# A change to a kernel

A Trainium2 kernel in raw Bass. Each change is traced through the code before it is run; then its result is given, and at the end why.

## The inputs

From the reference program:

~~~python
kernel_name = 'mk_hybrid_d2_jaxref_r8_2926e0'
~~~

The reference program's inputs, by name, type and shape:

~~~text
L0_attn_a_x: float32 [1, 2048, 128]
L0_attn_a_w_qkv: float32 [384, 128]
L0_attn_a_w_out: float32 [128, 128]
L0_attn_a_q_norm_w: float32 [8]
L0_attn_a_k_norm_w: float32 [8]
L0_attn_b_W_qk: float32 [128, 256]
L0_attn_b_b_qk: float32 [256]
L0_attn_b_W_v: float32 [128, 256]
L0_attn_b_b_v: float32 [256]
L0_attn_b_W_g: float32 [128, 256]
L0_attn_b_b_g: float32 [256]
L0_attn_b_W_o: float32 [256, 128]
L0_attn_b_b_o: float32 [128]
L0_ffn_Win: float32 [128, 64]
L0_ffn_bin_: float32 [64]
L0_ffn_W1: float32 [64, 16]
L0_ffn_b1: float32 [64, 16]
L0_ffn_W2: float32 [64, 16]
L0_ffn_b2: float32 [64]
L0_ffn_Wout: float32 [64, 128]
L0_ffn_bout: float32 [128]
L1_attn_a_W_qkv: float32 [384, 128]
L1_attn_a_W_out: float32 [128, 128]
L1_attn_b_time_decay: float32 [128]
L1_attn_b_time_first: float32 [128]
L1_attn_b_time_mix_k: float32 [1, 1, 128]
L1_attn_b_time_mix_v: float32 [1, 1, 128]
L1_attn_b_time_mix_r: float32 [1, 1, 128]
L1_attn_b_Wk: float32 [128, 128]
L1_attn_b_Wv: float32 [128, 128]
L1_attn_b_Wr: float32 [128, 128]
L1_attn_b_Wo: float32 [128, 128]
L1_ffn_ln1_w: float32 [128]
L1_ffn_ln1_b: float32 [128]
L1_ffn_ln2_w: float32 [128]
L1_ffn_ln2_b: float32 [128]
L1_ffn_conv_w: float32 [128, 1, 3]
L1_ffn_attn_w: float32 [128, 384]
L1_ffn_proj_w: float32 [128, 128]
L1_ffn_router_w: float32 [128, 4]
L1_ffn_expert_wv: float32 [4, 128, 1024]
L1_ffn_expert_proj: float32 [4, 512, 128]
~~~

## The kernel

This version passes the check below. Parts that the changes do not touch are left out, as marked.

~~~python
import numpy as np
import concourse.bass as bass
from concourse import mybir
from contextlib import ExitStack
F32 = mybir.dt.float32
BF16 = mybir.dt.bfloat16
ACT = mybir.ActivationFunctionType
ALU = mybir.AluOpType
AX = mybir.AxisListType
T, C, H = 2048, 128, 16
P = 128
NT = T // P
D = C // H
BANK = 512
QC = BANK // P
NQ = T // BANK
# ... lines 17 to 19 left out
SHIFT = 2
VD = 16
HG = 4
# ... lines 23 to 27 left out
    def __init__(self, sem):
        self.sem, self.sent = sem, 0
    def at(self, n):
        return n + self.sent if self.sent else n
    def done(self, n):
        self.sent += n
class Kernel:
    def __init__(self, nc, ctx):
        self.nc, self.ctx, self.counters, self.count = nc, ctx, {}, 0
    def counter(self, name):
        if name not in self.counters:
            self.counters[name] = Counter(self.ctx.enter_context(self.nc.semaphore(name)))
        return self.counters[name]
    def sb(self, name, shape, dtype=F32, ctx=None):
        self.count += 1
        return (ctx or self.ctx).enter_context(self.nc.sbuf_tensor(f"{name}_{self.count}", shape, dtype))
    def ps(self, name, shape, ctx, dtype=F32):
        self.count += 1
        return ctx.enter_context(self.nc.psum_tensor(f"{name}_{self.count}", shape, dtype))
class Chain:
    def __init__(self, eng, counter):
        self.eng, self.counter, self.n = eng, counter, 0
    def __call__(self, ins):
        self.n += 1
        ins.then_inc(self.counter.sem, 1)
        self.eng.wait_ge(self.counter.sem, self.counter.at(self.n))
def bcast(ap, axis, n):
    a = ap.unsqueeze(axis)
    shape = list(a.shape)
    shape[axis] = n
    return a.broadcast_to(shape)
# ... lines 59 to 75 left out
    for sig in stored:
# ... lines 77 to 81 left out
        tp = k.ps("weight_t", [P, BANK], ctx)
        loaded, turned, kept = k.counter("loaded"), k.counter("weights_turned"), k.counter("weights_kept")
# ... lines 84 to 96 left out
            def _(sp):
                with nc.allow_non_contiguous_dma(reason="per-channel vectors"):
                    for dst, src in plain:
                        sp.dma_start(dst, src).then_inc(loaded.sem, 16)
                sp.wait_ge(loaded.sem, loaded.at(16 * len(plain)))
            @block.tensor
            def _(pe):
                pe.wait_ge(loaded.sem, loaded.at(16 * len(plain)))
                for b in range(QC):
                    ins = nc.tensor.transpose(tp[:, b * P:(b + 1) * P], w["raw"][:, b, :], w["ident"][:])
                ins.then_inc(turned.sem, 1)
            @block.scalar
            def _(act):
                act.wait_ge(turned.sem, turned.at(1))
                nc.scalar.copy(w["wT"][:, 0:QC, :].rearrange("p a b -> p (a b)"), tp[:]).then_inc(kept.sem, 1)
            @block.vector
            def _(dve):
                dve.wait_ge(loaded.sem, loaded.at(16 * len(plain)))
                nc.vector.memset(w["mask_row"][:, 0:BANK - P], 0.0).then_inc(kept.sem, 1)
                nc.vector.tensor_copy(w["mask_row"][:, BANK - P:BANK], maskf[:]).then_inc(kept.sem, 1)
                nc.vector.tensor_copy(w["ident16"][:], w["ident"][:]).then_inc(kept.sem, 1)
# ... lines 118 to 161 left out
        at = slice(half * M0, half * M0 + M0)
# ... lines 163 to 171 left out
class RowStats:
    def __init__(self, k, w, src):
        self.nc, self.src, self.raw, self.mv = k.nc, src, w["row_stats"], w["row_mv"]
        self.read, self.ready = k.counter("row_stats_read"), k.counter("row_stats_ready")
# ... lines 176 to 195 left out
    def done(self):
        self.read.done(NQ)
        self.ready.done(NQ)
def load_roots(k, w):
    k.nc.scalar.sqrt(w["root"][:], w["mask_row"][:, 0:1])
class Norm:
    def __init__(self, k, w, src, dst, dst_t, banks, ctx, affine=None, order=tuple(range(NQ)), known=True, twice=False, conv=None, eps=1e-5):
        self.k, self.nc, self.w, self.src, self.dst, self.dst_t = k, k.nc, w, src, dst, dst_t
        self.banks, self.affine, self.order, self.known, self.twice, self.conv, self.eps = banks, affine, order, known, twice, conv, eps
        self.raw, self.mv = w["row_stats"], w["row_mv"]
        self.N = 2 if twice else 1
        self.std, self.rstd, self.shift = (k.sb("ln_" + n, [P, self.N, NT], F32, ctx) for n in ("std", "rstd", "shift"))
        self.step, self.var_ready, self.std_ready, self.scale_ready = (k.counter("ln_" + n) for n in ("step", "var", "std", "scale"))
        self.dve_rows, self.act_rows, self.turned, self.kept = (k.counter("ln_" + n) for n in ("dve_rows", "act_rows", "turned", "kept"))
        self.conv_step, self.convolved, self.first_out = k.counter("conv_step"), k.counter("convolved"), k.counter("first_norm")
        self.conv_steps = 0
    def dve(self, dve, between=None, hook=None):
        nc, mv, std, rstd = self.nc, self.mv, self.std, self.rstd
        chain = Chain(dve, self.step)
# ... lines 215 to 221 left out
        ins = nc.vector.tensor_scalar(std[:, 0], mv[:, :, 1], self.eps, None, ALU.add)
# ... lines 223 to 237 left out
        self.steps = chain.n
# ... lines 239 to 262 left out
    def convolve(self, dve, q):
        nc, at, cw = self.nc, q * BANK, self.w["conv_w"]
        chain = Chain(dve, self.conv_step)
        chain.n = 2 * q
        here = self.conv[:, at:at + BANK]
        dve.wait_ge(self.kept.sem, self.kept.at(q + 1))
# ... lines 269 to 277 left out
    def turn(self, pe, n):
        q = self.order[n]
        pe.wait_ge(self.dve_rows.sem, self.dve_rows.at(n + 1))
        pe.wait_ge(self.act_rows.sem, self.act_rows.at(n + 1))
        for i in range(QC):
            ins = self.nc.tensor.transpose(self.banks[n][:, i * P:(i + 1) * P], self.dst[:, QC * q + i, :], self.w["ident"][:])
        ins.then_inc(self.turned.sem, 1)
    def wait(self, eng, n):
        sig = self.kept if self.conv is None else self.convolved
        eng.wait_ge(sig.sem, sig.at(n + 1))
    def wait_read(self, eng):
        for sig in (self.dve_rows, self.act_rows):
            eng.wait_ge(sig.sem, sig.at(NQ))
    def done(self):
        self.step.done(self.steps)
        for sig in (self.var_ready, self.std_ready, self.scale_ready):
            sig.done(1)
        for sig in (self.dve_rows, self.act_rows, self.turned, self.kept):
            sig.done(NQ)
        if self.conv is not None:
            self.conv_step.done(2 * NQ)
            self.convolved.done(NQ)
        if self.twice:
            self.first_out.done(NQ)
def transpose_stage(k, jobs, ident):
    nc = k.nc
    with ExitStack() as ctx:
        tp = k.ps("turn", [P, 4, BANK], ctx)
        turned, kept = k.counter("turned"), k.counter("turn_kept")
        units = [(src, dst, q) for src, dst in jobs for q in range(src.shape[1] // QC)]
        with nc.Block() as block:
            @block.tensor
            def _(pe):
                for n, (src, dst, q) in enumerate(units):
                    if n >= 4:
                        pe.wait_ge(kept.sem, kept.at(n - 3))
                    for i in range(QC):
                        ins = nc.tensor.transpose(tp[:, n % 4, i * P:(i + 1) * P], src[:, QC * q + i, :], ident[:])
                    ins.then_inc(turned.sem, 1)
            @block.scalar
            def _(act):
                for n, (src, dst, q) in enumerate(units):
                    act.wait_ge(turned.sem, turned.at(n + 1))
                    nc.scalar.copy(dst[:, q * BANK:(q + 1) * BANK], tp[:, n % 4, :]).then_inc(kept.sem, 1)
        turned.done(len(units))
        kept.done(len(units))
def output_stage(k, w, pairs, x, turns=(), norm=None):
    nc = k.nc
    with ExitStack() as ctx:
        src_t = [k.sb(f"turned{n}", [P, T], F32, ctx) for n in range(len(pairs))]
        tp = k.ps("turn", [P, 4, BANK], ctx)
        out = k.ps("project", [P, 4, BANK], ctx)
        turned, kept = k.counter("turned"), k.counter("turn_kept")
        ready, used = k.counter("projected"), k.counter("project_kept")
        stats = RowStats(k, w, x)
        NP = len(pairs)
        units = [(pairs[m][0][:, QC * q:QC * q + QC, :], src_t[m][:, q * BANK:(q + 1) * BANK]) for q in range(NQ) for m in range(NP)]
        units += turns
        with nc.Block() as block:
            @block.tensor
            def _(pe):
                def turn(n):
                    if n >= 4:
                        pe.wait_ge(kept.sem, kept.at(n - 3))
                    if norm and n % NP == 0:
                        pe.wait_ge(norm.scaled.sem, norm.scaled.at(n // NP + 1))
                    for i in range(QC):
                        ins = nc.tensor.transpose(tp[:, n % 4, i * P:(i + 1) * P], units[n][0][:, i, :], w["ident"][:])
                    ins.then_inc(turned.sem, 1)
                def project(q):
                    pe.wait_ge(kept.sem, kept.at((q + 1) * NP))
                    for i in range(QC * q, QC * q + QC):
                        s = i - QC * q
                        for m in range(NP):
                            ins = nc.tensor.matmul(out[:, q, s * C:(s + 1) * C], src_t[m][:, i * P:(i + 1) * P], pairs[m][1],
                                                   start=m == 0, stop=m == NP - 1)
                    ins.then_inc(ready.sem, 1)
                for q in range(NQ):
                    for n in range(q * NP, q * NP + NP):
                        turn(n)
                    if q > 0:
                        project(q - 1)
                for n in range(NQ * NP, len(units)):
                    turn(n)
                project(NQ - 1)
            @block.scalar
            def _(act):
                if norm:
                    norm.act(act)
                for n, (_, dst) in enumerate(units):
                    act.wait_ge(turned.sem, turned.at(n + 1))
                    nc.scalar.copy(dst, tp[:, n % 4, :]).then_inc(kept.sem, 1)
                load_roots(k, w)
            @block.vector
            def _(dve):
                if norm:
                    norm.dve(dve)
                for q in range(NQ):
                    dve.wait_ge(ready.sem, ready.at(q + 1))
                    tiles = x[:, QC * q:QC * q + QC, :]
                    nc.vector.tensor_tensor(tiles, out[:, q, :].rearrange("p (i c) -> p i c", c=C), tiles, ALU.add).then_inc(used.sem, 1)
                    stats.follow(dve, q, used)
        turned.done(len(units))
        kept.done(len(units))
        ready.done(NQ)
        used.done(NQ)
# ... lines 384 to 431 stand in the diff
    half = D // 2
    BANKS = 4
    units = [(job, i) for i in range(NT) for job in jobs]
    NU = len(jobs) * QC
    normed = mode == "norm"
    biased = jobs[0][2] is not None
    with ExitStack() as ctx:
        rest = k.sb("parts_rest", [P, 2, 2, BANK], F32, ctx)
        work = k.sb("rope_work", [P, QC, 2 * C], F32, ctx)
        out = [k.ps(f"project{n}", [P, BANK], ctx) for n in range(BANKS)]
        tp = [k.ps(f"turned_qk{n}", [P, 2, BANK], ctx) for n in range(2)]
        norm = Norm(k, w, banks=[tp[n // 2][:, n % 2, :] for n in range(NQ)], ctx=ctx, **norm)
        loaded = k.counter("rest_loaded")
        projected, evacuated = k.counter("qkv_projected"), k.counter("qkv_evacuated")
        ready, turned = k.counter("qk_ready"), k.counter("qk_turned")
        first_cut, rested, second_cut, last_cut = (k.counter("part_" + n) for n in ("first", "rest", "second", "last"))
        step = k.counter("qk_step")
        stored = parts_stored(k)
# ... lines 450 to 457 left out
        counts = []
        def tiles(c):
# ... lines 460 to 462 left out
        def load_rows(eng, c):
            eng.wait_ge(stored[c].sem, stored[c].at(NS))
            cols = slice(c * BANK, (c + 1) * BANK)
            load_k(eng, rows[1], parts_dram[1], 0, range(PARTS), cols, begun[c])
            load_q(eng, rows[0], parts_dram[0], 0, range(PARTS), cols, begun[c])
        with nc.Block() as block:
            @block.tensor
            def _(pe):
                def project(c):
                    norm.wait(pe, c)
                    for n in range(NU * c, NU * c + NU):
                        (chunks, _, _), i = units[n]
                        if n >= BANKS:
                            pe.wait_ge(evacuated.sem, evacuated.at(n + 1 - BANKS))
                        width = chunks[0][1].shape[-1]
                        for m, (x_t, wgt) in enumerate(chunks):
                            ins = nc.tensor.matmul(out[n % BANKS][:, 0:width], x_t[:, i * P:(i + 1) * P], wgt,
                                                   start=(m == 0), stop=(m == len(chunks) - 1))
                        ins.then_inc(projected.sem, 1)
                def turn(c):
                    pe.wait_ge(ready.sem, ready.at(c + 1))
                    if c == 1:
                        norm.wait(pe, NQ - 1)
                    if c >= 2:
                        pe.wait_ge(rested.sem, rested.at(c - 1))
                    for s in range(2):
                        for i in range(QC):
                            ins = nc.tensor.transpose(tp[c % 2][:, s, i * P:(i + 1) * P], qkv[:, QC * c + i, s * C:(s + 1) * C], w["ident"][:])
                    ins.then_inc(turned.sem, 1)
# ... lines 492 to 502 left out
            def _(act):
                def evacuate(c):
                    for u in range(NU * c, NU * c + NU):
                        (_, dst, _), i = units[u]
                        act.wait_ge(projected.sem, projected.at(u + 1))
                        nc.scalar.copy(dst[:, i, :], out[u % BANKS][:, 0:dst.shape[-1]]).then_inc(evacuated.sem, 1)
                def square(c):
# ... lines 510 to 512 left out
                    nc.scalar.activation(sq[:], qkv[:, tiles(c), 0:2 * C], ACT.Square).then_inc(squared.sem, 1)
# ... lines 514 to 525 left out
                for n in range(NQ):
                    act.wait_ge(turned.sem, turned.at(n + 1))
                    if n >= 2:
                        act.wait_ge(stored[n - 2].sem, stored[n - 2].at(NS))
                    nc.scalar.copy(turned_sb[:, n % 2, :, 0, :], tp[n % 2][:]).then_inc(first_cut.sem, 1)
# ... lines 531 to 537 left out
                    nc.scalar.copy(turned_sb[:, n % 2, :, 1, :], rest[:, n % 2]).then_inc(second_cut.sem, 1)
# ... lines 539 to 543 left out
            def _(dve):
                chain = Chain(dve, step)
                def rotate(c, last):
                    if c > 0:
                        dve.wait_ge(ready.sem, ready.at(c))
# ... lines 549 to 619 left out
            def _(pool):
                with nc.allow_non_contiguous_dma(reason="per-channel vectors"):
                    for dst, src in loads:
                        pool.dma_start(dst, src).then_inc(loaded.sem, 16)
            @block.sync
            def _(sp):
                if rows:
                    pad_rows(sp, w, *rows, padded)
                for c in range(NQ):
                    sp.wait_ge(last_cut.sem, last_cut.at(c + 1))
                    cols = slice(c * BANK, (c + 1) * BANK)
# ... lines 631 to 640 left out
        for sig in (ready, turned, first_cut, rested, second_cut, last_cut):
            sig.done(NQ)
        for sig in stored:
# ... lines 644 to 650 left out
UNITS = [(g, j if g % 2 == 0 else NQ - 1 - j) for g in range(NG) for j in range(NQ)]
LOAD_STEPS = 10
def attention_plan():
    steps = [(u, kt) for u, (_, j) in enumerate(UNITS) for kt in range(QC * (j + 1))]
# ... lines 655 to 657 left out
    for u, (_, j) in enumerate(UNITS):
# ... lines 659 to 668 left out
    ring, at = [], 0
# ... lines 670 to 695 left out
    counts = []
    with ExitStack() as ctx:
        uq, uk = ([first_rows[n], k.sb(f"group_{what}", [P, HG, T], BF16, ctx)] for n, what in enumerate("qk"))
        probs = k.sb("probs", [P, PSLOTS, 2, BANK], F32, ctx)
        v9 = k.sb("v_ones", [P, NT, H, D + 1], F32, ctx)
# ... lines 701 to 719 left out
        v_cleared, v_ready, acc_cleared = k.counter("v_cleared"), k.counter("v_ready"), k.counter("acc_cleared")
# ... lines 721 to 760 left out
            def _(pool):
                nc.gpsimd.memset(v9[:], 1.0).then_inc(v_cleared.sem, 1)
                for n, t in enumerate(DIAG):
                    for hp in range(2):
                        pool.wait_ge(expd.sem, expd.at(2 * t + hp + 1))
                        tile = probs[:, (2 * t + hp) % PSLOTS, :, 0:P]
                        nc.gpsimd.affine_select(tile, tile, [[0, 2], [1, P]], ALU.is_ge, 0.0, base=0, channel_multiplier=-1).then_inc(cut.sem, 1)
# ... lines 768 to 808 left out
                        last = nc.tensor.transpose(ring[n % RBANKS][:, i * P:(i + 1) * P], ot[:, i * P:(i + 1) * P], w["ident"][:])
# ... lines 810 to 930 left out
        for sig in begun:
            sig.done(NL)
        for sig in padded:
# ... lines 934 to 938 left out
        for sig in shift_in:
# ... lines 940 to 949 left out
        for sig in (v_cleared, v_ready, acc_cleared):
            sig.done(1)
def spline_ffn_stage(k, w, xn_t, x, norm):
    nc = k.nc
    HALF = T // 2
    with ExitStack() as ctx:
# ... lines 956 to 960 left out
        norm = Norm(k, w, banks=[out[:, q, :] for q in range(NQ)], ctx=ctx, order=(0, 2, 1, 3), **norm)
# ... lines 962 to 964 left out
        with nc.Block() as block:
# ... lines 966 to 986 left out
            def _(act):
                norm.act(act)
                for c in range(2):
                    act.wait_ge(fed.sem, fed.at(c + 1))
                    nc.scalar.activation(s2[:, c * BANK:(c + 1) * BANK], sp_in[:, c, :], ACT.Identity,
                                         bias=w["bin"][:, 0:1]).then_inc(s_ready.sem, 1)
                act.wait_ge(s_ready.sem, s_ready.at(2))
                for h in range(INNER):
                    if h >= 4:
                        act.wait_ge(summed.sem, summed.at(h - 3))
                    nc.scalar.activation(knot[:, h % 4, :], s2[:], ACT.Relu, bias=w["b1"][:, h:h + 1],
                                         scale=w["W1"][:, h:h + 1]).then_inc(knots.sem, 1)
                load_roots(k, w)
            @block.gpsimd
            def _(pool):
                norm.wait_read(pool)
                nc.gpsimd.tensor_tensor(x[:], x[:], bcast(w["bout"][:], 1, NT), ALU.add).then_inc(biased.sem, 1)
            @block.vector
            def _(dve):
# ... lines 1006 to 1016 left out
                for q in range(NQ):
                    dve.wait_ge(out_ready.sem, out_ready.at(q + 1))
                    part = x[:, QC * q:QC * q + QC, :]
# ... lines 1020 to 1030 left out
def chunk_stage(k, w, kk, v, q_t, k_t, width, keep, out, inner=True):
# ... lines 1032 to 1036 left out
    with ExitStack() as ctx:
# ... lines 1038 to 1056 left out
        with nc.Block() as block:
# ... lines 1058 to 1132 left out
            def _(dve):
                nc.vector.memset(state[:, 0, :], 0.0).then_inc(u_kept.sem, 1)
                def stage_k(i, slot, first=False):
                    if not first:
                        dve.wait_ge(o_ready.sem, o_ready.at(i - (SLOTS - 1)))
                    nc.vector.tensor_copy(ks[:, slot, :], kk[:, bass.ds(i, 1), :]).then_inc(staged_k.sem, 1)
# ... lines 1139 to 1141 left out
                def body(i, slot, first_two=False, early=False, last=False, ahead=True):
                    par = slot % 2
                    if inner:
                        for b in range(NB):
# ... lines 1146 to 1148 left out
                            nc.vector.tensor_tensor(sm[:, par, b, :].rearrange("p (j t) -> p j t", t=P), st_ps[b][:].rearrange("p (j t) -> p j t", t=P),
                                                    bcast(w["keep_kq"][:], 1, QC), ALU.mult).then_inc(masked.sem, 1)
                    if not last:
# ... lines 1152 to 1154 left out
                        nc.vector.tensor_tensor(state[:, (slot + 1) % SLOTS, :], u_ps[:, 0:VW], keep, ALU.mult).then_inc(u_kept.sem, 1)
# ... lines 1156 to 1165 left out
            def _(act):
# ... lines 1167 to 1171 left out
                def copy_pv(i, first=False):
# ... lines 1173 to 1175 left out
                    nc.scalar.copy(ot[:], pv_ps[:]).then_inc(pv_copied.sem, 1)
                def take_out(i, par):
                    act.wait_ge(o_ready.sem, o_ready.at(i + 1))
                    nc.scalar.copy(out[:, bass.ds(i, 1), :], o_ps[par][:, 0:VW]).then_inc(o_used.sem, 1)
# ... lines 1180 to 1182 left out
                def stage_v(i, slot):
                    nc.scalar.copy(vs[:, slot, :, 0:width], v[:, bass.ds(i, 1), :].rearrange("p o (h e) -> p (o h) e", e=width)).then_inc(staged_v.sem, 1)
# ... lines 1185 to 1197 left out
                    body(slot, slot)
                with act.Fori(1, NT // SLOTS - 1) as n:
                    for slot in range(SLOTS):
                        body(SLOTS * n + slot, slot)
                for slot in range(SLOTS):
                    body(NT - SLOTS + slot, slot, more=False)
        staged.done(NS * NT)
        if not inner:
            staged_k.done(NT)
            staged_v.done(NT)
        if inner:
            spread_act.done(NT)
            cleared.done(1)
            pv_ready.done(NT)
            pv_copied.done(NT)
            s_full.done(NB * NT)
            masked.done(NB * NT)
        o_ready.done(NT)
# ... lines 1216 to 1281 stand in the diff
    ACTU = [(i, 0, min(i * P, LONG)) for i in range(5, NT)]
    DVEU = []
    for i in range(1, NT):
        at = 0 if i < 5 else LONG
        while at < i * P:
            DVEU.append((i, at, min(BANK, i * P - at)))
            at += BANK
    ND = NT // QC
    NA, NV = len(ACTU), ND + len(DVEU)
    DRING = 3
    assert NV % DRING == 0
    OW = 32
    with ExitStack() as ctx:
        qm, km = (k.sb(f"head_{n}", [P, 2, T], BF16, ctx) for n in "qk")
        sm = k.sb("own_scores", [P, 2, T], F32, ctx)
        sa = k.sb("own_positive", [P, 2, T], F32, ctx)
        vh = k.sb("ret_v_head", [P, 2, NT, OW], F32, ctx)
        twice = k.sb("twice_sum", [P, OW], F32, ctx)
        ot = k.sb("own_out_turned", [P, BANK], F32, ctx)
        a_ps = [k.ps(f"abs_act_ps{n}", [P, LONG], ctx) for n in range(2)]
        d_ps = [k.ps(f"abs_dve_ps{n}", [P, BANK], ctx) for n in range(DRING)]
        o_ps = k.ps("own_out_ps", [P, BANK], ctx)
        loaded = [k.counter(f"ret_rows_loaded{n}") for n in range(2)]
        a_full, a_used, d_full, d_used = (k.counter("abs_" + n) for n in ("act_full", "act_used", "dve_full", "dve_used"))
        v_ready, abs_ready = k.counter("ret_v_ready"), k.counter("own_abs_ready")
# ... lines 1307 to 1321 left out
        with nc.Block() as block:
            @block.sync
            def _(sp):
                def body(h, par, first=False):
# ... lines 1326 to 1328 left out
                    for a in range(PARTS):
# ... lines 1330 to 1333 left out
                        sp.dma_start(qm[at, par, :], bcast(q_rows[h, a], 0, PARTS)).then_inc(loaded[par].sem, 16)
# ... lines 1335 to 1342 left out
            def _(pool):
# ... lines 1344 to 1346 left out
                nc.gpsimd.memset(part[:], 0.0).then_inc(cleared.sem, 1)
# ... lines 1348 to 1360 left out
                def body(h, par, first=False):
# ... lines 1362 to 1364 left out
                    nc.gpsimd.tensor_copy(vh[:, par, :, 0:VD], v[:, :, bass.ds(h * VD, VD)]).then_inc(v_ready.sem, 1)
# ... lines 1366 to 1369 left out
                nc.gpsimd.tensor_tensor(x[:], x[:], bcast(w["b_o"][:], 1, NT), ALU.add).then_inc(biased.sem, 1)
# ... lines 1371 to 1377 left out
            def _(pe):
                def own_out(h, par, piece, first=False):
                    if piece == 0:
                        pe.wait_ge(v_ready.sem, v_ready.at(h + 1))
# ... lines 1382 to 1394 left out
                        ins = nc.tensor.transpose(o_ps[:, j * P:(j + 1) * P], ot[:, j * P:(j + 1) * P], w["ident"][:])
                    ins.then_inc(o_turned.sem, 1)
                def body(h, turn, par, first=False, second=False):
                    pe.wait_ge(loaded[par].sem, loaded[par].at(turn * NL + NL))
                    for kind, n in order:
                        if kind == "a":
# ... lines 1401 to 1403 left out
                            i, at, width = ACTU[n]
# ... lines 1405 to 1417 left out
                        else:
                            i, at, width = DVEU[n - ND]
# ... lines 1420 to 1436 left out
            def _(act):
# ... lines 1438 to 1443 left out
                def body(h, par, first=False):
                    for n, (i, at, width) in enumerate(ACTU):
# ... lines 1446 to 1448 left out
                        ps = a_ps[(par * NA + n) % 2][:, 0:width]
# ... lines 1450 to 1457 left out
            def _(dve):
# ... lines 1459 to 1467 left out
                def body(h, par, first=False, first_two=False):
                    for n in range(NV):
# ... lines 1470 to 1476 left out
                        else:
                            i, at, width = DVEU[n - ND]
# ... lines 1479 to 1506 left out
class HeadNorm:
    def __init__(self, k, w, part, diag, ret, gate, ctx):
        self.k, self.part, self.diag, self.ret, self.gate = k, part, diag, ret, gate
        self.den = k.sb("ret_den", [P, NT, H], F32, ctx)
        self.sq = k.sb("ret_sq", [P, NT, H * VD], F32, ctx)
        self.ms = k.sb("ret_ms", [P, NT, H], F32, ctx)
        self.step, self.squared, self.ms_ready, self.std_ready, self.scaled = (
            k.counter("ret_" + n) for n in ("step", "squared", "ms", "std", "scaled"))
    def act(self, act):
        nc, ms = self.k.nc, self.ms
        nc.scalar.activation(self.sq[:], self.ret[:], ACT.Square).then_inc(self.squared.sem, 1)
        act.wait_ge(self.ms_ready.sem, self.ms_ready.at(1))
        nc.scalar.sqrt(ms[:], ms[:]).then_inc(self.std_ready.sem, 1)
    def dve(self, dve):
        nc, den, ms, sq = self.k.nc, self.den, self.ms, self.sq
        chain = Chain(dve, self.step)
# ... lines 1523 to 1539 left out
        self.steps = chain.n
    def done(self):
        self.step.done(self.steps)
        for sig in (self.squared, self.ms_ready, self.std_ready):
            sig.done(1)
        self.scaled.done(NQ)
def rwkv_stage(k, w, xn_t, x, norm):
    nc = k.nc
    with ExitStack() as ctx:
# ... lines 1549 to 1552 left out
        num = k.sb("wkv_num", [P, T + 1], F32, ctx)
        den = k.sb("wkv_den", [P, T + 1], F32, ctx)
        grow, add, e1, e2, gap, top, low, seed, ln_low, sig, y_t = (
            k.sb(n, [P, T], F32, ctx) for n in ("carry_factor", "new_factor", "past_factor", "own_factor", "own_gap", "wkv_top",
                                                "wkv_low", "low_seed", "low_ln", "receptance", "rwkv_t"))
        kp, vp = (k.ps(n, [P, NQ, BANK], ctx) for n in ("key_ps", "value_ps"))
        norm = Norm(k, w, banks=[vp[:, q, :] for q in range(NQ)], ctx=ctx, **norm)
        stats = RowStats(k, w, x)
        step, act_step = k.counter("rwkv_step"), k.counter("rwkv_act_step")
# ... lines 1562 to 1564 left out
        low_ready, seeded, sig_ready, y_ready, projected, added = (
            k.counter("rwkv_" + n) for n in ("low", "seeded", "sig", "y", "projected", "added"))
        counts, act_counts = [], []
# ... lines 1568 to 1571 left out
        with nc.Block() as block:
            @block.tensor
            def _(pe):
                def project(n, q, out, fed):
                    at = q * BANK
                    nc.tensor.matmul(out[:, q, :], wa[:, n, :], xn_t[:, at:at + BANK], start=True, stop=False)
                    lag = 1 if q == 0 else 0
                    nc.tensor.matmul(out[:, q, lag:], wb[:, n, :], xn_t[:, at + lag - 1:at + BANK - 1], start=False, stop=True).then_inc(fed.sem, 1)
# ... lines 1580 to 1595 left out
                        ins = nc.tensor.matmul(vp[:, q, i * P:(i + 1) * P], y_t[:, (QC * q + i) * P:(QC * q + i + 1) * P], w["wT"][:, 11, :],
                                               start=True, stop=True)
# ... lines 1598 to 1601 left out
                nc.scalar.activation(wa[:, 0, :], w["wT"][:, 8, :], ACT.Copy, scale=w["mix"][:, 0:1]).then_inc(wa_ready.sem, 1)
# ... lines 1603 to 1605 left out
                    nc.scalar.activation(wa[:, n, :], w["wT"][:, 8 + n, :], ACT.Copy, scale=w["mix"][:, n:n + 1]).then_inc(wa_ready.sem, 1)
# ... lines 1607 to 1625 left out
            def _(dve):
# ... lines 1627 to 1656 left out
                def add_out(q):
                    dve.wait_ge(projected.sem, projected.at(q + 1))
                    tiles = x[:, QC * q:QC * q + QC, :]
# ... lines 1660 to 1664 left out
                        nc.vector.tensor_scalar(wb[:, n, :], w["wT"][:, 8 + n, :], om[:, n:n + 1], None, ALU.mult).then_inc(wb_ready.sem, 1)
# ... lines 1666 to 1692 left out
def experts_stage(k, w, h_t, y, x, norm):
    nc = k.nc
    NF = DFF // P
    with ExitStack() as ctx:
# ... lines 1697 to 1706 left out
        norm = Norm(k, w, banks=[t[:] for t in gp + vp], ctx=ctx, **norm)
        stats = RowStats(k, w, x)
        routed, step, added = k.counter("routed"), k.counter("route_step"), k.counter("moe_added")
        upped, gated, hid_ready, downed, out_used = (k.counter("expert_" + n) for n in ("up", "gate", "hidden", "down", "used"))
        counts = []
        with nc.Block() as block:
# ... lines 1713 to 1748 left out
            def _(pool):
                norm.wait_read(pool)
                nc.gpsimd.tensor_tensor(x[:], x[:], y[:], ALU.add).then_inc(added.sem, 1)
            @block.scalar
            def _(act):
                norm.act(act)
                def body(n, first=False):
                    for g in range(E * NF):
                        act.wait_ge(upped.sem, upped.at(n * (2 * E * NF) + (2 * g + 1)))
                        if not first or g >= 4:
                            act.wait_ge(hid_ready.sem, hid_ready.at(n * (E * NF) + (g - 3)))
                        nc.scalar.activation(gate[:, g % 4, :], gp[g % 2][:], ACT.Silu).then_inc(gated.sem, 1)
                body(0, first=True)
                with act.Fori(1, NQ) as n:
                    body(n)
                load_roots(k, w)
            @block.vector
            def _(dve):
# ... lines 1767 to 1778 left out
                def add_out(n, e):
                    dve.wait_ge(downed.sem, downed.at(n * E + (e + 1)))
                    for s in range(QC):
# ... lines 1782 to 1785 left out
                        nc.vector.scalar_tensor_tensor(xi, op[e % 2][:, s * P:(s + 1) * P], pick[:, bass.ds(i, 1), e % E], xi,
                                                       ALU.mult, ALU.add).then_inc(out_used.sem, 1)
                    if e < 0:
                        block_stats(n)
                def block_stats(n):
                    tiles = [n * QC - QC + s for s in range(QC)]
# ... lines 1792 to 1830 left out
        def _(sp):
            sp.dma_start(out.rearrange("o (t p) c -> p (o t) c", p=P), x[:]).then_inc(stored.sem, 16)
            sp.wait_ge(stored.sem, stored.at(16))
    stored.done(16)
def first_group_rows(k, ctx):
    return [k.sb(f"first_group_{what}", [P, HG, T], BF16, ctx) for what in "qk"]
def turned_parts(k, ctx):
    return k.sb("parts_t", [P, 2, 2, PARTS, BANK], BF16, ctx)
def softmax_layer(k, w, qkv, wo, parts_dram, rows, x, turns=()):
    y = qkv[:, :, 0:C]
    attention_stage(k, w, qkv, parts_dram, rows, float(D) ** -0.5, y)
    output_stage(k, w, [(y, wo)], x, turns)
def spline_layer(k, w, x):
    with ExitStack() as ctx:
        xn = k.sb("xn", [P, NT, C], F32, ctx)
        xn_t = k.sb("xn_t", [P, T], F32, ctx)
        spline_ffn_stage(k, w, xn_t, x, dict(src=x, dst=xn, dst_t=xn_t))
def retention_layer(k, w, x, parts_dram):
    with ExitStack() as ctx:
        qkv = k.sb("ret_qkv", [P, NT, BANK], F32, ctx)
        gate = k.sb("ret_gate", [P, NT, H * VD], F32, ctx)
        parts_t = turned_parts(k, ctx)
        with ExitStack() as inner:
            xn = k.sb("xn", [P, NT, C], F32, inner)
            xn_t = k.sb("xn_t", [P, T], F32, inner)
            jobs = [([(xn_t, w["w_qkv_r"][:])], qkv, w["b_qkv_r"][:]), ([(xn_t, w["w_g"][:])], gate, w["b_g"][:])]
            qkv_stage(k, w, jobs, qkv, parts_dram, "decay", parts_t, dict(src=x, dst=xn, dst_t=xn_t))
        part = k.sb("abs_part", [P, H, NT, 3], F32, ctx)
        diag = k.sb("abs_diag", [P, H, NT], F32, ctx)
        ret = k.sb("ret_out", [P, NT, H * VD], F32, ctx)
        with ExitStack() as inner:
            q_t = k.sb("ret_q_t", [P, T], F32, inner)
            transpose_stage(k, [(qkv[:, :, 0:C], q_t)], w["ident"])
            chunk_stage(k, w, qkv[:, :, C:2 * C], qkv[:, :, 2 * C:], q_t, None, VD, w["bd16"][:], ret, inner=False)
        retention_heads_stage(k, w, qkv[:, :, 2 * C:], parts_dram, part, diag, ret, gate, x)
        output_stage(k, w, [(gate[:, :, b * C:(b + 1) * C], w["w_o_r"][:, b, :]) for b in range(2)], x,
                     norm=HeadNorm(k, w, part, diag, ret, gate, ctx))
def linear_layer(k, w, x):
# ... lines 1869 to 1886 stand in the diff
        xn = k.sb("xn", [P, NT, C], F32, ctx)
        rwkv_stage(k, w, xn_t, x, dict(src=x, dst=xn, dst_t=xn_t))
def conv_moe_layer(k, w, x, parts_dram):
    nc = k.nc
    with ExitStack() as ctx:
        y = k.sb("moe_y", [P, NT, C], F32, ctx)
        with ExitStack() as inner:
            qkv = k.sb("qkv", [P, NT, 3 * C], F32, inner)
            rows, parts_t = first_group_rows(k, inner), turned_parts(k, inner)
            with ExitStack() as first:
                h = k.sb("ln1", [P, NT, C], F32, first)
                h_t = k.sb("ln1_t", [P, T], F32, first)
                hc_t = k.sb("conv_t", [P, T], F32, first)
                norm = dict(src=x, dst=h, dst_t=h_t, affine=(w["ln1_w"], w["ln1_b"]), twice=True, conv=hc_t)
                qkv_stage(k, w, [([(hc_t, w["attn_w"][:])], qkv, None)], qkv, parts_dram, "rope", parts_t, norm, rows=rows, first_norm=y)
            softmax_layer(k, w, qkv, w["proj_w"][:], parts_dram, rows, y)
        with ExitStack() as inner:
            h = k.sb("ln2", [P, NT, C], F32, inner)
            h_t = k.sb("ln2_t", [P, T], F32, inner)
            experts_stage(k, w, h_t, y, x, dict(src=y, dst=h, dst_t=h_t, affine=(w["ln2_w"], w["ln2_b"])))
def build(nc, d, out):
    ctx = ExitStack()
    with ctx:
        k = Kernel(nc, ctx)
        w = {name: k.sb(name, shape, dtype) for name, shape, dtype in [
            ("X", [P, NT, C], F32), ("wT", [P, 12, C], F32), ("ident", [P, P], F32), ("ident16", [P, P], BF16),
# ... lines 1913 to 1929 left out
        with ExitStack() as inner:
            w["raw"] = k.sb("raw_weights", [P, 12, C], F32, inner)
            qkv = k.sb("qkv", [P, NT, 3 * C], F32, inner)
            rows, parts_t = first_group_rows(k, inner), turned_parts(k, inner)
            with ExitStack() as first:
                xn = k.sb("xn", [P, NT, C], F32, first)
                xn_t = k.sb("xn_t", [P, T], F32, first)
# ... lines 1937 to 1949 left out
def shape_constants():
# ... lines 1951 to 1954 left out
    def tiles(a):
# ... lines 1956 to 1991 left out
~~~

## The check

Each version is built for the chip and then run in the instruction-level simulator with its race detector on. The run must end, and the outputs must be finite and agree with the reference within bounds. A version can fail by a data race, a semaphore race, a deadlock, NaN or inf, wrong values, a read of memory that it has not written, or a refusal by the build. The simulator fills memory that was never written with NaN and refuses most reads of bytes that still belong to an earlier tile. The race detector takes semaphore waits and drains, with what follows from them, as order. Queue order serves between TensorE's matmuls and transposes, except in the row-tile case below; on another engine it does not order a compute instruction's write after an earlier compute instruction's read, whatever the distance. It also counts as data races, when nothing orders them, two engines on one PSUM bank and 32-partition quadrant, reads included; two matmuls from different row tiles of one tiling mode into one bank and quadrant; and two Pool instructions in which different Q7 cores both read or both write the same 16 partitions, the cores being counted from each operand's start partition. A wait on an engine's compute instruction covers its earlier compute instructions. Most reads of SBUF or PSUM bytes last written under another tensor's name are refused, padding included.

## Change 1, to the kernel above

~~~diff
--- before.py
+++ after.py
@@ -384,48 +384,99 @@
         stats.done()
         if norm:
             norm.done()
-def project_stage(k, w, jobs, norm):
+def linear_project_stage(k, w, wgt, kk, v9, q_t, k_t, norm):
     nc = k.nc
+    PAIR = 2
+    NH = NT // PAIR
+    BLOCK = BANK // (PAIR * P)
     with ExitStack() as ctx:
-        BANKS = 4
-        out = k.ps("project", [P, BANKS, BANK], ctx)
+        low = k.sb("elu_exp", [P, 2, BANK], F32, ctx)
+        qq = k.sb("lin_q", [P, NT, C], F32, ctx)
+        out = k.ps("project", [P, 2, 2, BANK], ctx)
         tp = k.ps("ln_t", [P, NQ, BANK], ctx)
         norm = Norm(k, w, banks=[tp[:, q, :] for q in range(NQ)], ctx=ctx, **norm)
-        ready, kept = k.counter("projected"), k.counter("project_kept")
-        units = [(job, i) for i in range(NT) for job in jobs]
+        projected, clipped, exped = k.counter("projected"), k.counter("elu_clipped"), k.counter("elu_exp")
+        q_ready, k_ready, v_ready, ones = k.counter("lin_q_ready"), k.counter("lin_k_ready"), k.counter("v9_ready"), k.counter("v9_ones")
+        turned, kept = k.counter("turned"), k.counter("turn_kept")
         with nc.Block() as block:
+            @block.gpsimd
+            def _(pool):
+                nc.gpsimd.memset(v9[:], 1.0).then_inc(ones.sem, 1)
             @block.tensor
             def _(pe):
-                norm.turn(pe, 0)
-                for n, ((chunks, dst, bias), i) in enumerate(units):
-                    if n % (QC * len(jobs)) == 0:
-                        if i // QC + 1 < NQ:
-                            norm.turn(pe, i // QC + 1)
-                        norm.wait(pe, i // QC)
-                    if n >= BANKS:
-                        pe.wait_ge(kept.sem, kept.at(n + 1 - BANKS))
-                    width = chunks[0][1].shape[-1]
-                    for c, (x_t, wgt) in enumerate(chunks):
-                        ins = nc.tensor.matmul(out[:, n % BANKS, 0:width], x_t[:, i * P:(i + 1) * P], wgt,
-                                               start=(c == 0), stop=(c == len(chunks) - 1))
-                    ins.then_inc(ready.sem, 1)
+                def project(n):
+                    norm.wait(pe, n // BLOCK)
+                    if n >= 2:
+                        pe.wait_ge(k_ready.sem, k_ready.at(n - 1))
+                        pe.wait_ge(v_ready.sem, v_ready.at(n - 1))
+                    for i in range(PAIR):
+                        t = PAIR * n + i
+                        x_t = norm.dst_t[:, t * P:(t + 1) * P]
+                        nc.tensor.matmul(out[:, n % 2, 0, i * 2 * C:(i + 1) * 2 * C], x_t, wgt[:, 0:2 * C], start=True, stop=True)
+                        ins = nc.tensor.matmul(out[:, n % 2, 1, i * C:(i + 1) * C], x_t, wgt[:, 2 * C:3 * C], start=True, stop=True)
+                    ins.then_inc(projected.sem, 1)
+                def turn(c):
+                    pe.wait_ge(k_ready.sem, k_ready.at(BLOCK * (c + 1)))
+                    if c == 0:
+                        pe.wait_ge(norm.kept.sem, norm.kept.at(NQ))
+                    if c >= 2:
+                        pe.wait_ge(kept.sem, kept.at(2 * (c - 1)))
+                    for s, src in enumerate((qq, kk)):
+                        for i in range(QC):
+                            ins = nc.tensor.transpose(tp[:, 2 * (c % 2) + s, i * P:(i + 1) * P], src[:, QC * c + i, :], w["ident"][:])
+                        ins.then_inc(turned.sem, 1)
+                for n in range(NQ):
+                    norm.turn(pe, n)
+                for c in range(NQ):
+                    for n in range(BLOCK * c, BLOCK * c + BLOCK):
+                        project(n)
+                    if c > 0:
+                        turn(c - 1)
+                turn(NQ - 1)
             @block.scalar
             def _(act):
+                def keep(c):
+                    cols = slice(c * BANK, (c + 1) * BANK)
+                    for s, (dst, scale) in enumerate(((q_t, float(D) ** -0.5), (k_t, 1.0))):
+                        act.wait_ge(turned.sem, turned.at(2 * c + s + 1))
+                        nc.scalar.activation(dst[:, cols], tp[:, 2 * (c % 2) + s, :], ACT.Copy, scale=scale).then_inc(kept.sem, 1)
                 norm.act(act)
+                for n in range(NH):
+                    act.wait_ge(clipped.sem, clipped.at(n + 1))
+                    nc.scalar.activation(low[:, n % 2], low[:, n % 2], ACT.Exp).then_inc(exped.sem, 1)
+                    if n == 0:
+                        act.wait_ge(ones.sem, ones.at(1))
+                    tiles = slice(PAIR * n, PAIR * n + PAIR)
+                    nc.scalar.copy(v9[:, tiles, :].rearrange("p t (h e) -> p t h e", e=D + 1)[:, :, :, 0:D],
+                                   out[:, n % 2, 1, 0:PAIR * C].rearrange("p (t h d) -> p t h d", t=PAIR, d=D)).then_inc(v_ready.sem, 1)
+                    if n >= BLOCK and n % BLOCK == BLOCK - 1:
+                        keep(n // BLOCK - 1)
+                keep(NQ - 1)
             @block.vector
             def _(dve):
+                def clip(n):
+                    dve.wait_ge(projected.sem, projected.at(n + 1))
+                    if n >= 2:
+                        dve.wait_ge(q_ready.sem, q_ready.at(n - 1))
+                        dve.wait_ge(k_ready.sem, k_ready.at(n - 1))
+                    nc.vector.tensor_scalar(low[:, n % 2], out[:, n % 2, 0, :], 0.0, None, ALU.min).then_inc(clipped.sem, 1)
+                def grow(n):
+                    tiles = slice(PAIR * n, PAIR * n + PAIR)
+                    dve.wait_ge(exped.sem, exped.at(n + 1))
+                    for s, (dst, ready) in enumerate(((qq, q_ready), (kk, k_ready))):
+                        x, e = (ap.rearrange("p (t s c) -> p s t c", t=PAIR, s=2)[:, s] for ap in (out[:, n % 2, 0, :], low[:, n % 2, :]))
+                        nc.vector.scalar_tensor_tensor(dst[:, tiles, :], x, 0.0, e, ALU.max, ALU.add).then_inc(ready.sem, 1)
                 norm.dve(dve)
-                for n, ((chunks, dst, bias), i) in enumerate(units):
-                    width = chunks[0][1].shape[-1]
-                    dve.wait_ge(ready.sem, ready.at(n + 1))
-                    o = out[:, n % BANKS, 0:width]
-                    if bias is not None:
-                        ins = nc.vector.tensor_tensor(dst[:, i, :], o, bias, ALU.add)
-                    else:
-                        ins = nc.vector.tensor_copy(dst[:, i, :], o)
-                    ins.then_inc(kept.sem, 1)
-        ready.done(len(units))
-        kept.done(len(units))
+                for n in range(NH):
+                    clip(n)
+                    if n > 0:
+                        grow(n - 1)
+                grow(NH - 1)
+        for sig in (projected, clipped, exped, q_ready, k_ready, v_ready):
+            sig.done(NH)
+        ones.done(1)
+        turned.done(2 * NQ)
+        kept.done(2 * NQ)
         norm.done()
 def qkv_stage(k, w, jobs, qkv, parts_dram, mode, turned_sb, norm, loads=(), rows=None, first_norm=None):
     nc = k.nc
@@ -1216,66 +1267,26 @@
         o_used.done(NT)
         u_ready.done(NT)
         u_kept.done(NT)
-def linear_features_stage(k, w, qkv, v9):
-    nc = k.nc
-    with ExitStack() as ctx:
-        low = k.sb("elu_exp", [P, NT, 2 * C], F32, ctx)
-        clipped, exped, step, v_step = k.counter("elu_clipped"), k.counter("elu_exp"), k.counter("elu_step"), k.counter("v9_step")
-        v_act = k.counter("v9_act")
-        SHARE = 10
-        counts = []
-        with nc.Block() as block:
-            @block.vector
-            def _(dve):
-                chain = Chain(dve, step)
-                for n in range(2):
-                    nc.vector.tensor_scalar(low[:, :, n * C:(n + 1) * C], qkv[:, :, n * C:(n + 1) * C], 0.0, None, ALU.min).then_inc(clipped.sem, 1)
-                for n in range(2):
-                    dve.wait_ge(exped.sem, exped.at(n + 1))
-                    part = qkv[:, :, n * C:(n + 1) * C]
-                    chain(nc.vector.scalar_tensor_tensor(part, part, 0.0, low[:, :, n * C:(n + 1) * C], ALU.max, ALU.add))
-                chain(nc.vector.tensor_scalar(qkv[:, :, 0:C], qkv[:, :, 0:C], float(D) ** -0.5, None, ALU.mult))
-                counts.append(chain.n)
-            @block.scalar
-            def _(act):
-                for n in range(2):
-                    act.wait_ge(clipped.sem, clipped.at(n + 1))
-                    part = low[:, :, n * C:(n + 1) * C]
-                    nc.scalar.activation(part, part, ACT.Exp).then_inc(exped.sem, 1)
-                act.wait_ge(v_step.sem, v_step.at(1))
-                for i in range(SHARE, NT):
-                    ins = nc.scalar.copy(v9[:, i, :].rearrange("p (h e) -> p h e", e=D + 1)[:, :, 0:D],
-                                         qkv[:, i, 2 * C:3 * C].rearrange("p (h d) -> p h d", d=D))
-                ins.then_inc(v_act.sem, 1)
-            @block.gpsimd
-            def _(pool):
-                nc.gpsimd.memset(v9[:], 1.0).then_inc(v_step.sem, 1)
-                pool.wait_ge(v_step.sem, v_step.at(1))
-                for i in range(SHARE):
-                    ins = nc.gpsimd.tensor_copy(v9[:, i, :].rearrange("p (h e) -> p h e", e=D + 1)[:, :, 0:D],
-                                                qkv[:, i, 2 * C:3 * C].rearrange("p (h d) -> p h d", d=D))
-                ins.then_inc(v_step.sem, 1)
-        clipped.done(2)
-        exped.done(2)
-        step.done(counts[0])
-        v_step.done(2)
-        v_act.done(1)
-def linear_divide_stage(k, num, y):
-    nc = k.nc
-    with ExitStack() as ctx:
-        den = k.sb("linear_den", [P, NT, H], F32, ctx)
-        step = k.counter("linear_divide")
-        counts = []
-        with nc.Block() as block:
-            @block.vector
-            def _(dve):
-                chain = Chain(dve, step)
-                n = num[:].rearrange("p t (h e) -> p t h e", e=D + 1)
-                chain(nc.vector.tensor_scalar(den[:], n[:, :, :, D], 1e-6, None, ALU.max))
-                chain(nc.vector.reciprocal(den[:], den[:]))
-                chain(nc.vector.tensor_tensor(y.rearrange("p t (h d) -> p t h d", d=D), n[:, :, :, 0:D], bcast(den[:], 3, D), ALU.mult))
-                counts.append(chain.n)
-        step.done(counts[0])
+class LinearDivide:
+    def __init__(self, k, num, y, ctx):
+        self.k, self.num, self.y = k, num, y
+        self.den = k.sb("linear_den", [P, NT, H], F32, ctx)
+        self.step, self.scaled = k.counter("linear_divide"), k.counter("linear_divided")
+    def act(self, act):
+        pass
+    def dve(self, dve):
+        nc, den = self.k.nc, self.den
+        chain = Chain(dve, self.step)
+        n = self.num[:].rearrange("p t (h e) -> p t h e", e=D + 1)
+        chain(nc.vector.tensor_scalar(den[:], n[:, :, :, D], 1e-6, None, ALU.max))
+        chain(nc.vector.reciprocal(den[:], den[:]))
+        for q in range(NQ):
+            tiles = slice(QC * q, QC * q + QC)
+            nc.vector.tensor_tensor(self.y[:, tiles, :].rearrange("p t (h d) -> p t h d", d=D), n[:, tiles, :, 0:D], bcast(den[:, tiles], 3, D), ALU.mult).then_inc(self.scaled.sem, 1)
+        self.steps = chain.n
+    def done(self):
+        self.step.done(self.steps)
+        self.scaled.done(NQ)
 def retention_heads_stage(k, w, v, parts_dram, part, diag, ret, gate, x):
     nc = k.nc
     LONG = 2 * BANK
@@ -1869,18 +1880,14 @@
     with ExitStack() as ctx:
         xn_t = k.sb("xn_t", [P, T], F32, ctx)
         with ExitStack() as inner:
-            qkv = k.sb("lin_qkv", [P, NT, 3 * C], F32, inner)
+            kk = k.sb("lin_k", [P, NT, C], F32, inner)
             v9 = k.sb("v9", [P, NT, H * (D + 1)], F32, inner)
+            q_t, k_t = (k.sb(f"lin_{n}_t", [P, T], F32, inner) for n in "qk")
             with ExitStack() as first:
                 xn = k.sb("xn", [P, NT, C], F32, first)
-                project_stage(k, w, [([(xn_t, w["wT"][:, 4:7, :].rearrange("p b c -> p (b c)"))], qkv, None)], dict(src=x, dst=xn, dst_t=xn_t))
-            linear_features_stage(k, w, qkv, v9)
-            q_t = xn_t
-            k_t = k.sb("lin_k_t", [P, T], F32, inner)
-            transpose_stage(k, [(qkv[:, :, 0:C], q_t), (qkv[:, :, C:2 * C], k_t)], w["ident"])
-            chunk_stage(k, w, qkv[:, :, C:2 * C], v9, q_t, k_t, D + 1, w["bd9"][:], v9)
-            linear_divide_stage(k, v9, qkv[:, :, 0:C])
-            output_stage(k, w, [(qkv[:, :, 0:C], w["wT"][:, 7, :])], x)
+                linear_project_stage(k, w, w["wT"][:, 4:7, :].rearrange("p b c -> p (b c)"), kk, v9, q_t, k_t, dict(src=x, dst=xn, dst_t=xn_t))
+            chunk_stage(k, w, kk, v9, q_t, k_t, D + 1, w["bd9"][:], v9)
+            output_stage(k, w, [(kk, w["wT"][:, 7, :])], x, norm=LinearDivide(k, v9, kk, inner))
 def rwkv_layer(k, w, x):
     with ExitStack() as ctx:
         xn_t = k.sb("xn_t", [P, T], F32, ctx)
~~~

### Trace

1. Hunks in order.
   - `project_stage` becomes `linear_project_stage`: SBUF `low` [P,2,512] and `qq` [P,16,128]; PSUM `out` [P,2,2,512] and `tp` [P,4,512]; counters `projected`, `elu_clipped`, `elu_exp`, `lin_q_ready`, `lin_k_ready`, `v9_ready`, `v9_ones`, `turned`, `turn_kept`.
   - `linear_features_stage` and `linear_divide_stage` go; `LinearDivide` comes, with `linear_den` and counters `linear_divide` and `linear_divided`.
   - `linear_layer` allocates `kk`, `v9`, `q_t`, `k_t`, drops `qkv` and the call of `transpose_stage`, and passes `LinearDivide` as `norm` to `output_stage`.

2. Space. `out` takes 2*2*2 KiB = 4 banks and `tp` 4 banks, 8 in all, the same as the old stage. In SBUF the layer's named buffers in the projection are `xn_t` 8, `kk` 8, `v9` 9, `q_t`+`k_t` 16, `xn` 8, `low` 4, `qq` 8: about 61 KiB. The retention layer's `qkv` 32, `gate` 16, `ret` 16, `part` 3, `qm`+`km` 16, `sm`+`sa` 32 and `vh` 4 already stand far above that. Space closes.

3. Constants: PAIR 2, NH 8, BLOCK = 512/256 = 2. Unit n holds tiles 2n and 2n+1, in column block n//2. `norm.wait(pe, n // BLOCK)` asks for `ln_kept` n//2+1: unit 0 needs block 0, unit 5 (tiles 10, 11) block 2, unit 7 block 3. Four tiles make a block, so the reads of `dst_t` are covered.

4. Do two `start=True` matmuls in one bank harm each other? Bank (n%2,0) takes tile i at columns 256i..256i+255, bank (n%2,1) at 128i. The PSUM page of the Trainium skill says that the first-matmul flag clears status bits of the bank, not data. Each product is one matmul, so nothing accumulates afterwards and tile 0's result survives. Widths 256 and 128 keep within 512.

5. Reuse of `out`. project(2) waits `k_ready` 1 and `v_ready` 1. `k_ready` 1 is the second instruction of grow(0), which follows grow(0)'s q half and clip(0) on DVE, and that wait covers those earlier reads. `v_ready` 1 is the ACT copy out of bank (0,1). project(7) waits for 6 and 6: grow(5) and copy 5, the last users of parity 1. DVE reads only bank (·,0) and ACT only bank (·,1), so those two engines never share a bank here.

6. Does ACT's v copy lack a wait on `projected`? It follows `act.wait_ge(clipped.sem, clipped.at(n + 1))`; clip(n) itself waited `projected` n+1, and that increment sits on the unit's last matmul. TensorE matmuls complete in program order, as the tensor page states. The chain reaches the v bank.

7. `low`. clip(2) overwrites slot 0 after `q_ready` 1 and `k_ready` 1, thus after both reads of grow(0), which had waited `exped` 1, the end of exp(0). exp(2) waits `clipped` 3. The order clip 0, clip 1, grow 0, clip 2, grow 1 never asks for a grow still to come. Slot 1 goes alike: clip(7) waits for 6, and grow(5) has been issued before it.

8. The operands of grow: bank columns are t*256 + s*128 + c, and `"p (t s c) -> p s t c"` with `[:, s]` gives [P,2,128], matching `dst[:, tiles, :]`. s=0 is q and s=1 is k, since the weights are `wgt[:, 0:2 * C]`. One input is in PSUM and one in SBUF, which keeps the one-PSUM-input rule. max(x,0)+exp(min(x,0)) is the old formula, and q's D**-0.5 moves into the copy into `q_t`; the unscaled `qq` has no other reader.

9. `tp` reuse. turn(0) writes banks 0 and 1 after `norm.kept` NQ, turn(1) banks 2 and 3, later on the same queue. turn(2) waits `kept` 2 (both copies of keep(0)), turn(3) `kept` 4. The lines where Norm reads its banks are left out; `kept` is the signal its own `convolve` and `wait` use for the evacuated block, and all four are awaited. Data: turn(c) waits `k_ready` 2(c+1), so tiles up to 4c+3 of `kk` are written, and those of `qq` by earlier DVE instructions. `turned` rises once per s, inside the s loop, eight in total; keep(3) waits 7 and 8. Counts agree with `done(2 * NQ)`.

10. Can PE and ACT lock? ACT enters keep(0) at n=3, after exp 3 and v copy 3. turn(0) follows project(3), which needed `k_ready` 2 and `v_ready` 2, and turn(0) itself needs `k_ready` 2 = grow(1), dependent on `exped` 2. All precede. keep(1) at n=5 needs turn(1), after project(5), needing `k_ready` 4 = grow(3): `exped` 4 has come, and clip(4), ahead of grow(3), needs project(4) only. keep(2) at n=7 needs turn(2) after project(7), with 6, 6 and `kept` 2. turn(3) needs grow(7), on `exped` 8, issued before keep(2). No cycle. All four norm turns first also stand: they use four separate banks and wait only for normalised rows.

11. `v9`. Pool sets it to 1.0; ACT waits `ones` 1 before its first copy, and every later copy is behind that wait. The destination [P,2,16,8] leaves element 8 of each group at 1.0. The source `"p (t h d)"` over 256 columns has the same shape. Does anything read `v9` too soon? `chunk_stage` begins after this Block, where the removed stages also handed `qkv` on without a wait.

12. `chunk_stage` now receives `kk` as a tensor rather than a slice; the printed use is `kk[:, bass.ds(i, 1), :]`, and `v9` already came as a tensor. `q_t` and `k_t` are filled in all four 512-column blocks under their own names. Left-out lines there cannot be judged further.

13. `LinearDivide`: both chained steps wait for themselves, so `den` is complete before the multiplications. Shapes per q: [P,4,16,8] against `bcast(den[:, tiles], 3, D)`, [P,4,16,8]. They write `kk`, last read in the preceding stage. In `output_stage` NP=1, so turn(n) waits `scaled` n+1 for n 0..3, exactly the tiles 4n..4n+3 it transposes. `norm.dve` stands before the DVE loop and needs nothing from PE, so no wait closes on itself. `done` credits 2 and 4, as incremented. `den` lives in `inner`, which outlasts the stage, and `act` is an empty method called once.

14. Counters. Each increment has one producing engine per counter in these stages, and `done` totals are 8, 8, 8, 8, 8, 8, 1, 8, 8. The shared `projected`, `turned` and `turn_kept` go on from their `sent`.

15. Weighing. No fault was met on any printed line. The riskiest new access is PE's transposes into `tp` banks that Norm had used; `pe.wait_ge(norm.kept.sem, norm.kept.at(NQ))` and `kept.at(2 * (c - 1))` close it. The residual doubt is in unseen lines of Norm and `chunk_stage`. The forecast is that the version passes.

Verdict before the run: it passes the check (chance of passing: 88 in 100).

### Result

The version passed the check. It also gave the right result on a Trainium2 chip.

## Why change 1 passed

A near version failed with a data race:

~~~text
PsumBankConflict: PSUM bank conflict (core 0): DVE READ(project_167) and the earlier Activation READ(project_167) both use PSUM bank 0, partitions 0-31, and nothing orders them: the earlier instruction is Activation instruction #720 and engine DVE is only synchronized with Activation instructions through #719.
Prior Instruction I-10103 : ACT TensorCopy wait:S[v9_ones]>=1 out=[dt.float32@v9_161_set:[[2304, 128], [9, 32], [1, 8]]] in=[dt.float32@project_167_set+256:[[2048, 128], [512, 2], [1, 128]]]  update:S[v9_ready]++1
[cut]
~~~

From that version to this one:

~~~diff
--- before.py
+++ after.py
@@ -391,7 +391,7 @@
     BLOCK = BANK // (PAIR * P)
     with ExitStack() as ctx:
-        low = k.sb("elu_exp", [P, 2, PAIR, 2 * C], F32, ctx)
+        low = k.sb("elu_exp", [P, 2, BANK], F32, ctx)
         qq = k.sb("lin_q", [P, NT, C], F32, ctx)
-        out = k.ps("project", [P, 2, PAIR, BANK], ctx)
+        out = k.ps("project", [P, 2, 2, BANK], ctx)
         tp = k.ps("ln_t", [P, NQ, BANK], ctx)
         norm = Norm(k, w, banks=[tp[:, q, :] for q in range(NQ)], ctx=ctx, **norm)
@@ -412,5 +412,7 @@
                     for i in range(PAIR):
                         t = PAIR * n + i
-                        ins = nc.tensor.matmul(out[:, n % 2, i, 0:3 * C], norm.dst_t[:, t * P:(t + 1) * P], wgt, start=True, stop=True)
+                        x_t = norm.dst_t[:, t * P:(t + 1) * P]
+                        nc.tensor.matmul(out[:, n % 2, 0, i * 2 * C:(i + 1) * 2 * C], x_t, wgt[:, 0:2 * C], start=True, stop=True)
+                        ins = nc.tensor.matmul(out[:, n % 2, 1, i * C:(i + 1) * C], x_t, wgt[:, 2 * C:3 * C], start=True, stop=True)
                     ins.then_inc(projected.sem, 1)
                 def turn(c):
@@ -447,5 +449,5 @@
                     tiles = slice(PAIR * n, PAIR * n + PAIR)
                     nc.scalar.copy(v9[:, tiles, :].rearrange("p t (h e) -> p t h e", e=D + 1)[:, :, :, 0:D],
-                                   out[:, n % 2, :, 2 * C:3 * C].rearrange("p t (h d) -> p t h d", d=D)).then_inc(v_ready.sem, 1)
+                                   out[:, n % 2, 1, 0:PAIR * C].rearrange("p (t h d) -> p t h d", t=PAIR, d=D)).then_inc(v_ready.sem, 1)
                     if n >= BLOCK and n % BLOCK == BLOCK - 1:
                         keep(n // BLOCK - 1)
@@ -458,11 +460,11 @@
                         dve.wait_ge(q_ready.sem, q_ready.at(n - 1))
                         dve.wait_ge(k_ready.sem, k_ready.at(n - 1))
-                    nc.vector.tensor_scalar(low[:, n % 2], out[:, n % 2, :, 0:2 * C], 0.0, None, ALU.min).then_inc(clipped.sem, 1)
+                    nc.vector.tensor_scalar(low[:, n % 2], out[:, n % 2, 0, :], 0.0, None, ALU.min).then_inc(clipped.sem, 1)
                 def grow(n):
                     tiles = slice(PAIR * n, PAIR * n + PAIR)
                     dve.wait_ge(exped.sem, exped.at(n + 1))
                     for s, (dst, ready) in enumerate(((qq, q_ready), (kk, k_ready))):
-                        cols = slice(s * C, (s + 1) * C)
-                        nc.vector.scalar_tensor_tensor(dst[:, tiles, :], out[:, n % 2, :, cols], 0.0, low[:, n % 2, :, cols], ALU.max, ALU.add).then_inc(ready.sem, 1)
+                        x, e = (ap.rearrange("p (t s c) -> p s t c", t=PAIR, s=2)[:, s] for ap in (out[:, n % 2, 0, :], low[:, n % 2, :]))
+                        nc.vector.scalar_tensor_tensor(dst[:, tiles, :], x, 0.0, e, ALU.max, ALU.add).then_inc(ready.sem, 1)
                 norm.dve(dve)
                 for n in range(NH):
~~~

The likeliest break was a PSUM bank shared by VectorE and ScalarE. While ScalarE copies v out of `out[:, n % 2, 1, 0:PAIR * C]`, VectorE may run `grow` of the same unit on `out[:, n % 2, 0, :]`. Nothing orders the two: `grow(n)` waits only for `exped` n+1, which rises before the v copy on ScalarE. What keeps it right is the layout: q and k of both tiles fill bank (n%2, 0), 2 × 256 columns, and v sits alone in bank (n%2, 1).

The near version wrote each tile's 384 columns into its own bank, `out[:, n % 2, i, 0:3 * C]`. Its v copy read `[512, 2], [1, 128]` from offset 256, columns 256 to 383 of both banks, while VectorE read columns 0 to 255 of the same banks. The message names ScalarE's copy #720, with VectorE synchronized only through #719. The VectorE instruction is cut; it is likely `grow`'s `scalar_tensor_tensor` after its `exped` wait, with #719 the exp.

The rule is the PSUM page's: two engines on one bank and quadrant collide, reads and disjoint columns included. The message applies it. TensorE's rewrite of either bank is held by the waits on `k_ready` and `v_ready`.

The trace in hindsight. The forecast was right. Step 5 decided it: "DVE reads only bank (·,0) and ACT only bank (·,1)" is the property the near version lacked, though step 15 ranked the `tp` reuse as riskier. One clause is false, without effect: step 10 says that clip(4) "needs project(4) only", but it also waits for `q_ready` 3 and `k_ready` 3, which come from grow(2), earlier on the same engine. Recounted: BLOCK = 512/256 = 2; `turned` rises 2 × 4 = 8; project(7) waits 6 and 6; turn(3) waits `kept` 4. Steps 9 and 12 rested partly on left-out lines of `Norm` and `chunk_stage`, and step 11 on the order between blocks; step 2's space sum was a comparison, not a full total. The pass settles these for the simulator, and the reported right result on the chip agrees.

To carry over. When ScalarE and VectorE evacuate parts of one matmul result without a wait between them, list which PSUM bank each instruction touches. Disjoint columns of one bank still collide, even read against read.
